# A change to a kernel

A Trainium2 kernel in raw Bass. Each change is traced through the code before it is run; then its result is given, and at the end why.

## The inputs

From the reference program:

~~~python
kernel_name = 'mk_metaformer_d2_conv_nhwc96_4aa879'
~~~

The reference program's inputs, by name, type and shape:

~~~text
x: float32 [16, 64, 64, 96]
L0_conv_W1: float32 [384, 96]
L0_conv_b1: float32 [384]
L0_conv_W2: float32 [96, 384]
L0_conv_b2: float32 [96]
L0_conv_coef: float32 [384, 3]
L0_ffn_W1: float32 [384, 96]
L0_ffn_b1: float32 [384]
L0_ffn_W2: float32 [96, 384]
L0_ffn_b2: float32 [96]
L1_conv_W_in: float32 [384, 96]
L1_conv_conv_w: float32 [192, 3]
L1_conv_conv_b: float32 [192]
L1_conv_W_x: float32 [38, 192]
L1_conv_W_dt: float32 [192, 6]
L1_conv_b_dt: float32 [192]
L1_conv_A_log: float32 [192, 16]
L1_conv_D: float32 [192]
L1_conv_W_out: float32 [96, 192]
L1_ffn_W1: float32 [384, 96]
L1_ffn_b1: float32 [384]
L1_ffn_W2: float32 [96, 384]
L1_ffn_b2: float32 [96]
~~~

## The kernel

This version passes the check below. Parts that the changes do not touch are left out, as marked.

~~~python
from contextlib import ExitStack
import concourse.bass as bass
from concourse import mybir
F32 = mybir.dt.float32
F16 = mybir.dt.float16
BF16 = mybir.dt.bfloat16
E5M2 = mybir.dt.float8e5
ACT = mybir.ActivationFunctionType
ALU = mybir.AluOpType
AX_X = mybir.AxisListType.X
SIDE = 64
C = 96
HID = 384
HB = HID // 128
TOKENS = SIDE * SIDE
BANK = 512
GRID = 100
class Chain:
    def __init__(self, eng, sem):
        self.eng, self.sem, self.base, self.n = eng, sem, 0, 0
    def mark(self, ins):
        ins.then_inc(self.sem, 1)
        self.n += 1
    def wait(self):
        self.eng.wait_ge(self.sem, self.base + self.n)
    def done(self, ins):
        self.mark(ins)
        self.wait()
    def enter(self, i, per):
        self.start = self.base + self.n
        self.per = per
        self.base, self.n = self.start + i * per, 0
    def leave(self, count):
        assert self.n == self.per, (self.n, self.per)
        self.base, self.n = self.start + count * self.per, 0
    def restart(self):
        self.wait()
        self.eng.sem_clear(self.sem)
        self.base = self.n = 0
def conv_layer(nc, x, x_out, w, consts):
    images = x.shape[0]
    PAIRS = images // 2
    STEP_C = 4
    UP_STEPS = C // STEP_C
    GC = 5
    GROUPS = GRID // GC
    GN = GC * GRID
    DN_C = 8
    DN_STEPS = C // DN_C
    PIECES = 4
    ROWS = SIDE // PIECES
    LAST_Q = GROUPS // 2 - 1
    START = GROUPS // 2 - 2 * PIECES
    HALF_H = SIDE // 2
    OUT_STEPS = HALF_H * C // BANK
    EPS = 1e-6
    UP_USES = UP_STEPS // 2
    FINE_USES = GROUPS // 2
    PER_IMAGE = [FINE_USES + OUT_STEPS // 2, FINE_USES, GROUPS, GROUPS, GROUPS,
                 FINE_USES + DN_STEPS // 2, FINE_USES + DN_STEPS // 2, OUT_STEPS // 2]
    FIRST = [UP_USES, UP_USES, 0, 0, 0, 0, 0, 0]
    USES = [first + 2 * per for first, per in zip(FIRST, PER_IMAGE)]
    with ExitStack() as ctx:
        def sb(name, shape, dt=F32):
            return ctx.enter_context(nc.sbuf_tensor("conv_" + name, shape, dt))
        def sem(name):
            return ctx.enter_context(nc.semaphore("conv_" + name))
        ps = ctx.enter_context(nc.psum_tensor("conv_ps", [128, 8, BANK], F32))
        image = sb("image", [128, HALF_H, C])
        raw = sb("raw", [128, SIDE, C])
        normed = sb("normed", [128, C, SIDE])
        squares = sb("squares", [128, ROWS, C])
        wide = sb("wide", [128, GRID, C])
# ... lines 74 to 89 left out
        var_sums = sb("var_sums", [128, SIDE])
        stds = sb("stds", [128, SIDE])
        rstds = sb("rstds", [128, SIDE])
        weights_loaded = sem("weights_loaded")
        const_summed = sem("const_summed")
# ... lines 95 to 98 left out
        raw_loaded = sem("raw_loaded")
        centred = sem("centred")
        squared = sem("squared")
        varied = sem("varied")
        rooted = sem("rooted")
        normed_ready = sem("normed_ready")
        staged_ready = sem("staged_ready")
        slope_ready = sem("slope_ready")
# ... lines 107 to 110 left out
        N_LOADS = 8
        def settle(eng):
            eng.sem_inc(settled, 1)
        def nth(p, k, local):
            return p * USES[k] + local
        def up_use(s):
            return s % 2, s // 2
        def image_use(k, i, local):
            return FIRST[k] + i * PER_IMAGE[k] + local
        def dn_use(i, s):
            k = 5 + s % 2
            return k, image_use(k, i, FINE_USES + s // 2)
        def out_use(i, s):
            return (0, image_use(0, i, FINE_USES + s // 2)) if s % 2 == 0 else (7, image_use(7, i, s // 2))
        def hidden_use(i, q, odd):
            return i * GROUPS + q * 2 + odd
        block = ctx.enter_context(nc.Block())
        @block.sync
        def _(sp):
# ... lines 130 to 132 left out
            sp.dma_start(w1_t[0:C, :], w["w1_t"]).then_inc(weights_loaded, 16)
            sp.dma_start(w1_t[C:C + 1, :], w["b1"].unsqueeze(0)).then_inc(weights_loaded, 16)
            sp.dma_start(w2_t[:], w["w2_t"].rearrange("(j p) c -> p j c", p=128)).then_inc(weights_loaded, 16)
            sp.dma_start(coef[:], w["coef"].rearrange("(j p) k -> p j k", p=128)).then_inc(weights_loaded, 16)
            sp.dma_start(b2_row[:], w["b2"].unsqueeze(0)).then_inc(weights_loaded, 16)
            def load_raw(first):
                for i in range(2):
                    sp.dma_start(raw[64 * i:64 * i + 64, :, :], x[first(i)].rearrange("b h w c -> (b w) h c")
                                 ).then_inc(raw_loaded, 16)
            load_raw(lambda i: slice(i, i + 1))
            sp.wait_ge(const_ready, 1)
            sp.dma_start(narrow[GRID:GRID + 1, :, :], const_row[:].unsqueeze(1).to_broadcast([1, SIDE, C])
                         ).then_inc(const_placed, 16)
            sp.sem_inc(image_stored, 32)
            def halves(t, b):
                return [t[b].rearrange("b (s h) w c -> s (b w) h c", s=2)[s] for s in range(2)]
# ... lines 149 to 171 left out
        def _(dve):
            v = nc.vector
            own = Chain(dve, dve_own)
            for k in (0, 2, 3, 4, 5, 7):
                dve.sem_inc(emptied[k], 1)
            own.mark(v.memset(eps[:], EPS))
            own.done(v.memset(fine[C:C + 1, :, :], 1.0))
            dve.wait_ge(weights_loaded, 16 * N_LOADS)
            dve.wait_ge(const_summed, 1)
            v.tensor_tensor(const_row[:], ps[0:1, 7, 0:C], b2_row[:], ALU.add).then_inc(const_ready, 1)
            def rows_of(t):
                return slice(t * ROWS, (t + 1) * ROWS)
            def centre(p, t):
                rows = rows_of(t)
                if t == 0:
                    dve.wait_ge(raw_loaded, (p + 1) * 32)
                own.done(v.tensor_reduce(sums[:, rows], raw[:, rows, :], AX_X, ALU.add))
                own.done(v.tensor_scalar(means[:, rows], sums[:, rows], 1.0 / C, None, ALU.mult))
                v.tensor_tensor(raw[:, rows, :], raw[:, rows, :],
                                means[:, rows].unsqueeze(2).to_broadcast([128, ROWS, C]),
                                ALU.subtract).then_inc(centred, 1)
            def variance(p, t):
                rows = rows_of(t)
                dve.wait_ge(squared, p * PIECES + t + 1)
                v.tensor_reduce(var_sums[:, rows], squares[:], AX_X, ALU.add).then_inc(varied, 1)
            def scale(p, t):
                rows = rows_of(t)
                dve.wait_ge(rooted, p * PIECES + t + 1)
                own.done(v.reciprocal(rstds[:, rows], stds[:, rows]))
                v.tensor_tensor(normed[:, :, rows].rearrange("w c h -> w h c"), raw[:, rows, :],
                                rstds[:, rows].unsqueeze(2).to_broadcast([128, ROWS, C]),
                                ALU.mult).then_inc(normed_ready, 1)
            def to_fine(p, i, q):
                dve.wait_ge(filled[0], nth(p, 0, image_use(0, i, q)) + 1)
                v.tensor_copy(fine[0:C, 0, :], ps[0:C, 0, 0:GN]).then_inc(emptied[0], 1)
            def polys_of(p, i, q, odd, first=False):
                at = hidden_use(i, q, odd)
                if not first:
                    dve.wait_ge(filled[5 + odd], nth(p, 5 + odd, image_use(5 + odd, i, q)))
                for j in range(HB):
                    dve.wait_ge(slope_ready, (p * 2 * GROUPS + at) * HB + j + 1)
                    v.tensor_tensor(poly[:, odd, j, :], ps[:, 2 + j, 0:GN], slope[:, j, :],
                                    ALU.mult).then_inc(emptied[2 + j], 1)
            def to_mixed(p, i, q):
                dve.wait_ge(filled[5], nth(p, 5, image_use(5, i, q)) + 1)
                v.tensor_copy(mixed[:, :, bass.ds(q * (2 * GC), GC)],
                              ps[0:GRID, 5, 0:GC * C].rearrange("h (w c) -> h c w", w=GC)).then_inc(emptied[5], 1)
            def step(p, i, q):
                to_fine(p, i, q)
                polys_of(p, i, q - 1, 1)
                to_mixed(p, i, q - 1)
                polys_of(p, i, q, 0)
            def body(p, last):
# ... lines 225 to 230 left out
                for i in range(2):
                    to_fine(p, i, 0)
                    polys_of(p, i, 0, 0, True)
                    with_norm = i == 1 and not last
                    with dve.Fori(1, START if with_norm else GROUPS // 2) as q:
                        step(p, i, q)
                    if with_norm:
# ... lines 238 to 263 left out
            with dve.Fori(0, PAIRS - 1) as p:
                own.enter(p, 3 * PIECES)
                body(p, False)
            own.leave(PAIRS - 1)
            body(PAIRS - 1, True)
        @block.scalar
        def _(act):
# ... lines 271 to 274 left out
            def square_of(p, t):
                rows = slice(t * ROWS, (t + 1) * ROWS)
                act.wait_ge(centred, p * PIECES + t + 1)
                s_.activation(squares[:], raw[:, rows, :], ACT.Square).then_inc(squared, 1)
            def root_of(p, t):
                rows = slice(t * ROWS, (t + 1) * ROWS)
                act.wait_ge(varied, p * PIECES + t + 1)
                s_.activation(stds[:, rows], var_sums[:, rows], ACT.Sqrt, bias=eps[:, 0:1],
                              scale=1.0 / C).then_inc(rooted, 1)
            def slopes_of(p, i, q, odd):
                for j in range(HB):
                    act.wait_ge(filled[2 + j], nth(p, 2 + j, hidden_use(i, q, odd)) + 1)
                    s_.activation(slope[:, j, :], ps[:, 2 + j, 0:GN], ACT.Identity, bias=coef[:, j, 1:2],
                                  scale=coef[:, j, 2:3]).then_inc(slope_ready, 1)
            def to_fine(p, i, q):
                act.wait_ge(filled[1], nth(p, 1, image_use(1, i, q)) + 1)
                s_.copy(fine[0:C, 1, :], ps[0:C, 1, 0:GN]).then_inc(emptied[1], 1)
            def to_mixed(p, i, q):
                act.wait_ge(filled[6], nth(p, 6, image_use(6, i, q)) + 1)
                s_.copy(mixed[:, :, bass.ds(q * (2 * GC) + GC, GC)],
                        ps[0:GRID, 6, 0:GC * C].rearrange("h (w c) -> h c w", w=GC)).then_inc(emptied[6], 1)
            def step(p, i, q):
                slopes_of(p, i, q - 1, 1)
                to_fine(p, i, q)
                slopes_of(p, i, q, 0)
                to_mixed(p, i, q - 1)
            def body(p, last):
# ... lines 302 to 307 left out
                for i in range(2):
                    to_fine(p, i, 0)
                    slopes_of(p, i, 0, 0)
                    with_norm = i == 1 and not last
                    with act.Fori(1, START if with_norm else GROUPS // 2) as q:
                        step(p, i, q)
                    if with_norm:
# ... lines 315 to 333 left out
        def _(pool):
            with pool.Fori(0, PAIRS) as p:
                for i in range(2):
                    on = slice(64 * i, 64 * i + 64)
                    with pool.Fori(0, GROUPS // 2) as q:
                        pool.wait_ge(emptied[0], nth(p, 0, UP_USES) + 1)
                        pool.wait_ge(emptied[1], nth(p, 1, UP_USES) + 1)
                        for odd in range(2):
                            pool.wait_ge(filled[odd], nth(p, odd, image_use(odd, i, q)))
                            nc.gpsimd.tensor_copy(staged[on, odd, :, :],
                                                  wide[on, bass.ds(q * (2 * GC) + odd * GC, GC), :]
                                                  ).then_inc(staged_ready, 1)
        @block.tensor
        def _(pe):
# ... lines 348 to 352 left out
            def to_grid(p, i, q, odd):
                on = slice(64 * i, 64 * i + 64)
                pe.wait_ge(staged_ready, (p * 2 + i) * GROUPS + q * 2 + odd + 1)
                pe.wait_ge(emptied[odd], nth(p, odd, image_use(odd, i, q)) + 1)
                for g in range(GC):
                    ins = t.matmul(ps[0:C, odd, g * GRID:(g + 1) * GRID], staged[on, odd, g, :], up_t[on, :],
                                   start=True, stop=True)
                ins.then_inc(filled[odd], 1)
            def hidden(p, i, q, odd):
                pe.wait_ge(emptied[odd], nth(p, odd, image_use(odd, i, q)) + 2)
                for j in range(HB):
                    pe.wait_ge(emptied[2 + j], nth(p, 2 + j, hidden_use(i, q, odd)) + 1)
                    t.matmul(ps[:, 2 + j, 0:GN], w1_t[:, j * 128:(j + 1) * 128], fine[:, odd, :],
                             start=True, stop=True).then_inc(filled[2 + j], 1)
            def mix(p, i, q, odd):
                pe.wait_ge(emptied[4], nth(p, 4, hidden_use(i, q, odd)) + 2)
                pe.wait_ge(emptied[5 + odd], nth(p, 5 + odd, image_use(5 + odd, i, q)) + 1)
                for g in range(GC):
                    for j in range(HB):
                        ins = t.matmul(ps[0:GRID, 5 + odd, g * C:(g + 1) * C], poly[:, odd, j, g * GRID:(g + 1) * GRID],
                                       w2_t[:, j, :], start=j == 0, stop=j == HB - 1)
                ins.then_inc(filled[5 + odd], 1)
            pe.wait_ge(const_ready, 1)
            pe.wait_ge(const_placed, 16)
            with pe.Fori(0, PAIRS) as p:
                pe.wait_ge(normed_ready, (p + 1) * PIECES)
                for s in range(UP_STEPS):
                    k, use = up_use(s)
                    pe.wait_ge(emptied[k], nth(p, k, use) + 1)
                    settle(pe)
                    for g in range(STEP_C):
                        for i in range(2):
                            on = slice(64 * i, 64 * i + 64)
                            ins = t.matmul(ps[on, k, g * GRID:(g + 1) * GRID], normed[on, s * STEP_C + g, :], up_t[on, :],
                                           start=True, stop=True)
                    ins.then_inc(filled[k], 1)
# ... lines 389 to 423 left out
def quantized_mlp(nc, name, x, x_out, w, ident_dram):
    PER = 4
    GROUP = 128 * PER
    tokens = x.shape[0] * TOKENS
    GROUPS = tokens // GROUP
    EPS = 1e-5
    U = 8
    SEED = 2
    T_BANK, H_BANK, O_BANK, STAT_BANK = 0, 2, 5, 7
    x_g = x.rearrange("b h w c -> (b h w) c").rearrange("(g p i) c -> g p i c", p=128, i=PER)
    out_g = x_out.rearrange("b h w c -> (b h w) c").rearrange("(g p i) c -> g p i c", p=128, i=PER)
    with ExitStack() as ctx:
        def sb(label, shape, dt=F32):
            return ctx.enter_context(nc.sbuf_tensor(f"{name}_{label}", shape, dt))
        def sem(label):
            return ctx.enter_context(nc.semaphore(f"{name}_{label}"))
        ps = ctx.enter_context(nc.psum_tensor(f"{name}_ps", [128, 8, BANK], F32))
        tok = sb("tok", [128, U, PER, C])
        normed = sb("normed", [128, 2, PER, C])
        stats = sb("stats", [128, PER, 6])
        moments = ps[:, STAT_BANK, 0:4 * PER].rearrange("p (s i k) -> p s i k", s=2, i=PER)
        rstds = ps[:, STAT_BANK, 4 * PER:5 * PER]
        stds = sb("stds", [128, 2, PER])
        x_q = sb("x_q", [C, 2, GROUP], E5M2)
        h_16 = sb("h_16", [128, 2, HB, GROUP], F16)
# ... lines 449 to 466 left out
        loaded = [sem(f"tokens{s}_loaded") for s in range(U)]
        stored = [sem("even_stored"), sem("odd_stored")]
        moments_ready = sem("moments_ready")
        stds_ready = sem("stds_ready")
        normed_ready = sem("normed_ready")
        transposed = sem("transposed")
        xq_ready = sem("xq_ready")
        hidden_ready = sem("hidden_ready")
        h16_ready = sem("h16_ready")
        hq_ready = sem("hq_ready")
        out_ready = sem("out_ready")
        o16_ready = sem("o16_ready")
        y16_ready = sem("y16_ready")
        result_ready = sem("result_ready")
        dve_own = sem("dve_own")
        block = ctx.enter_context(nc.Block())
        def over_steps(eng, step):
            for g in range(U):
                step(0, g, g)
            with eng.Fori(1, GROUPS // U - 1) as q:
                for k in range(U):
                    step(q, k, None)
            for g in range(GROUPS - U, GROUPS + 3):
                step(0, g, g)
        def has(g, lag):
            return g is None or 0 <= g - lag < GROUPS
        @block.sync
        def _(sp):
            for to, of in ((w1_f[:], w["w1_t"]), (w2_f[:], w["w2_t"].rearrange("(j p) c -> p j c", p=128)),
                           (b1_f[:], w["b1"].rearrange("(j p) -> p j", p=128)),
                           (b2_f[:], w["b2"].partition_broadcast(128)), (ident[:], ident_dram)):
                sp.dma_start(to, of, allow_slow_non_contiguous=True).then_inc(weights_loaded, 16)
            def load(q, k):
                g, s = q * U + k, k % U
                sp.dma_start(tok[:, s, :, :], x_g[bass.ds(g, 1)].rearrange("g p i c -> (g p) i c")).then_inc(loaded[s], 16)
            def store(q, k):
                g, s = q * U + k, k % U
                sp.wait_ge(result_ready, g + 1 + SEED)
                sp.dma_start(out_g[bass.ds(g, 1)].rearrange("g p i c -> (g p) i c"), tok[:, s, :, :]).then_inc(stored[s % 2], 16)
            def before():
                for k in range(U):
                    load(0, k)
            def body(q, k):
                store(q, k)
                sp.wait_ge(stored[(k - 1) % 2], (q * (U // 2) + (k + 1) // 2) * 16)
                load(q, k + U - 1)
            before()
            store(0, 0)
            last = GROUPS - U
            turns = last // U
            with sp.Fori(0, turns) as q:
                for k in range(1, U + 1):
                    body(q, k)
            for k in range(1, 1 + last % U):
                body(turns, k)
            for g in range(last + 1, GROUPS):
                store(0, g)
            for s in range(2):
                sp.wait_ge(stored[s], GROUPS // 2 * 16)
        @block.vector
        def _(dve):
            v = nc.vector
            own = Chain(dve, dve_own)
            own.mark(v.memset(eps[:], EPS))
            dve.sem_inc(hq_ready, SEED)
            dve.wait_ge(weights_loaded, 5 * 16)
            v.tensor_copy(w1_q[:], w1_f[:], saturate=False).then_inc(weights_ready, 1)
            v.tensor_copy(w2_q[:], w2_f[:], saturate=False).then_inc(weights_ready, 1)
            own.mark(v.tensor_copy(b1_8[:], b1_f[:], saturate=False))
            own.done(v.tensor_copy(b2_8[:], b2_f[:], saturate=False))
            own.mark(v.tensor_copy(b1_q[:], b1_8[:]))
            v.tensor_copy(b2_q[:], b2_8[:]).then_inc(weights_ready, 1)
            own.wait()
            def statistics(q, k):
                g, s = q * U + k, k % U
                dve.wait_ge(loaded[s], (q + k // U + 1) * 16)
                for i in range(PER):
                    own.mark(v.bn_stats(stats[:, i, :], tok[:, s, i, :]))
                own.wait()
                for i in range(PER):
                    ins = v.bn_aggr(moments[:, s % 2, i, :], stats[:, i, :])
                    own.mark(ins) if i < PER - 1 else ins.then_inc(moments_ready, 1)
                dve.wait_ge(moments_ready, g + 1)
            def normalize(q, k):
                g, s = q * U + k, k % U
                dve.wait_ge(stds_ready, g + 1)
                own.done(v.reciprocal(rstds[:], stds[:, s % 2, :]))
                for i in range(PER):
                    ins = v.scalar_tensor_tensor(normed[:, s % 2, i, :], tok[:, s, i, :], moments[:, s % 2, i, 0:1],
                                                 rstds[:, i:i + 1].to_broadcast([128, C]), ALU.subtract, ALU.mult)
                    own.mark(ins) if i < PER - 1 else ins.then_inc(normed_ready, 1)
            def relu(q, k):
                g, s = q * U + k, k % U
                dve.wait_ge(h16_ready, (g + 1) * HB)
                dve.wait_ge(hq_ready, g + SEED)
                for j in range(HB):
                    own.mark(v.tensor_scalar(r_16[:, j, :], h_16[:, s % 2, j, :], b1_q[:, j:j + 1], 0.0, ALU.add, ALU.max))
                own.wait()
                dve.wait_ge(o16_ready, g + 1)
                v.tensor_copy(h_q[:, s % 2, :, :], r_16[:], saturate=False).then_inc(hq_ready, 1)
            for g in range(2):
                statistics(0, g)
                normalize(0, g)
                own.restart()
            def step(q, k, g):
                own.restart()
                if has(g, -2):
                    statistics(q, k + 2)
                if has(g, 1):
                    relu(q, k - 1)
                if has(g, -2):
                    normalize(q, k + 2)
            over_steps(dve, step)
        @block.scalar
        def _(act):
            s_ = nc.scalar
            def root(q, k):
                g, s = q * U + k, k % U
                act.wait_ge(moments_ready, g + 1)
                s_.activation(stds[:, s % 2, :], moments[:, s % 2, :, 1], ACT.Sqrt, bias=eps[:, 0:1]).then_inc(stds_ready, 1)
            def to_h16(q, k, j):
                g = q * U + k
                if j == 0:
                    act.wait_ge(hq_ready, g + 1)
                act.wait_ge(hidden_ready, g * HB + j + 1)
                s_.copy(h_16[:, k % 2, j, :], ps[:, H_BANK + j, :]).then_inc(h16_ready, 1)
            def quantize(q, k):
                s = k % U
                s_.activation(x_q[:, s % 2, :], ps[0:C, T_BANK + s % 2, :], ACT.Copy, saturate=False).then_inc(xq_ready, 1)
            def to_o16(q, k):
                g, s = q * U + k, k % U
                act.wait_ge(y16_ready, g + 1)
                act.wait_ge(out_ready, g + 1)
                s_.copy(o_16[:, s % 2, :, :], ps[:, O_BANK + s % 2, 0:PER * C].rearrange("p (i c) -> p i c", i=PER)
                        ).then_inc(o16_ready, 1)
            act.sem_inc(o16_ready, SEED)
            root(0, 0)
            root(0, 1)
            act.wait_ge(transposed, 1)
            quantize(0, 0)
            def step(q, k, g):
                if has(g, -2):
                    root(q, k + 2)
                if has(g, 0):
                    to_h16(q, k, 0)
                    if has(g, -1):
                        quantize(q, k + 1)
                    to_h16(q, k, 1)
                    to_h16(q, k, 2)
                if has(g, 2):
                    to_o16(q, k - 2)
            over_steps(act, step)
        @block.gpsimd
        def _(pool):
            def add(q, k):
                g, s = q * U + k, k % U
                pool.wait_ge(o16_ready, g + 1 + SEED)
                pool.wait_ge(result_ready, g + 1)
                nc.gpsimd.tensor_tensor(y_16[:, s % 2, :, :], o_16[:, s % 2, :, :],
                                        b2_q[:].unsqueeze(1).to_broadcast([128, PER, C]), ALU.add).then_inc(y16_ready, 1)
                pool.wait_ge(y16_ready, g + 1 + SEED)
                nc.gpsimd.tensor_tensor(tok[:, s, :, :], tok[:, s, :, :], y_16[:, s % 2, :, :],
                                        ALU.add).then_inc(result_ready, 1)
            pool.sem_inc(result_ready, SEED)
            pool.sem_inc(y16_ready, SEED)
            pool.wait_ge(weights_ready, 3)
            with pool.Fori(0, GROUPS // U) as q:
                for k in range(U):
                    add(q, k)
        @block.tensor
        def _(pe):
            t = nc.tensor
            def transpose(q, k):
                s = k % U
                for i in range(PER):
                    ins = t.transpose(ps[0:C, T_BANK + s % 2, i * 128:(i + 1) * 128], normed[:, s % 2, i, :], ident[:])
                ins.then_inc(transposed, 1)
            def first(q, k):
                s = k % U
                for j in range(HB):
                    t.matmul(ps[:, H_BANK + j, :], w1_q[:, j * 128:(j + 1) * 128], x_q[:, s % 2, :],
                             start=True, stop=True).then_inc(hidden_ready, 1)
            def second(q, k):
                s = k % U
                for i in range(PER):
                    for j in range(HB):
                        ins = t.matmul(ps[:, O_BANK + s % 2, i * C:(i + 1) * C], h_q[:, s % 2, j, i * 128:(i + 1) * 128],
                                       w2_q[:, j, :], start=j == 0, stop=j == HB - 1)
                ins.then_inc(out_ready, 1)
            pe.wait_ge(weights_loaded, 5 * 16)
            pe.wait_ge(weights_ready, 3)
            pe.wait_ge(normed_ready, 1)
            transpose(0, 0)
            def step(q, k, g):
# ... lines 661 to 667 left out
                if has(g, -1):
                    pe.wait_ge(normed_ready, at + 2)
                    transpose(q, k + 1)
                if has(g, 0):
# ... lines 672 to 677 left out
def mamba_layer(nc, x, x_out, w, ident_dram, bc_rows):
    images = x.shape[0]
    PAIRS = images // 2
    T = BANK
    CHUNKS = TOKENS // T
    PER = T // 128
    D = 192
    JB = D // 64
    N = 16
    R = 6
    TAPS = 3
    HALO = TAPS - 1
    EPS = 1e-6
    COUNT = PAIRS * CHUNKS
    SLOTS = 4
    IN_ORDER = (0, 3, 1, 4, 2, 5)
    STATES = 8
    C_SLOTS = 4
    DVE_J = 2
    SPREADS = 4 * 16
    SEED = 2
# ... lines 699 to 701 left out
    with ExitStack() as ctx:
        def sb(label, shape, dt=F32):
            return ctx.enter_context(nc.sbuf_tensor(f"mamba_{label}", shape, dt))
        def sem(label):
            return ctx.enter_context(nc.semaphore(f"mamba_{label}"))
        ps = ctx.enter_context(nc.psum_tensor("mamba_ps", [128, 8, BANK], F32))
        B_BANK, DECAY_BANK, BANK_7 = 3, 4, 7
        tok = sb("tok", [128, SLOTS, 2, PER, C])
        normed = sb("normed", [128, 2, PER, C])
        stats = sb("stats", [128, 2 * PER, 6])
        moments = sb("moments", [128, 2 * PER, 2])
        var_eps = sb("var_eps", [128, 2 * PER])
        log_var = sb("log_var", [128, 2 * PER])
        guess = sb("guess", [128, 2 * PER])
        newton = sb("newton", [128, 2 * PER])
        rstds = sb("rstds", [128, 2 * PER])
        shift = sb("shift", [128, 2 * PER])
        u_t = sb("u_t", [C, 2, HALO + T])
# ... lines 720 to 763 left out
        rstds_ready = sem("rstds_ready")
        normed_ready = sem("normed_ready")
        transposed = sem("transposed")
        tail_saved = sem("tail_saved")
# ... lines 768 to 816 left out
        LOADED = 16 * len(loads)
        block = ctx.enter_context(nc.Block())
        def fresh(n):
            return (n % CHUNKS + CHUNKS - 1) // CHUNKS
        def over_chunks(eng, body, tail=1):
            body(0, True, False)
            with eng.Fori(1, COUNT - tail) as n:
                body(n, False, False)
            for n in range(COUNT - tail, COUNT):
                body(n, False, n == COUNT - 1)
        def slot(tile, k, count):
            return tile[:, bass.ds(k % count, 1)]
        def wait_past(eng, sem, value):
            if not isinstance(value, int) or value > 0:
                eng.wait_ge(sem, value)
        def settle(eng):
            eng.sem_inc(settled, 1)
        def spread_of(m, b, what):
            return spread[:, bass.ds(m % 2, 1), b, what, :, :].rearrange("p s j t -> p (s j) t")
        @block.sync
        def _(sp):
# ... lines 838 to 840 left out
            def address(n, b):
                return bass.ds(n + n // CHUNKS * CHUNKS + b * CHUNKS, 1)
            def load(n):
                for b in range(2):
                    sp.dma_start(slot(tok, n, SLOTS)[:, :, b, :, :], x_c[address(n, b)]
                                 .rearrange("g p i c -> p g i c")).then_inc(tokens_loaded, 16)
            def store(n):
                sp.wait_ge(result_ready, n * 2 + 2 + SEED)
                for b in range(2):
                    sp.dma_start(out_c[address(n, b)].rearrange("g p i c -> p g i c"),
                                 slot(tok, n, SLOTS)[:, :, b, :, :]).then_inc(stored, 16)
            def store_bc(m):
                sp.wait_ge(dbc_ready, m + 1)
                sp.dma_start(bc_rows[bass.ds(m % 2, 1)].rearrange("s r t -> (s r) t"), dbc[0:4 * N, :]
                             ).then_inc(bc_stored, 16)
            def row_of(m, i, first, q):
                at = first + i % 2 * N + i // 2 * 2 + q
                return bc_rows[bass.ds(m % 2, 1)].rearrange("s r t -> (s r) t")[at:at + 1, :].to_broadcast([64, T])
            def load_b(m, i):
                for q in range(2):
                    sp.dma_start(b_all[64 * q:64 * q + 64, i % C_SLOTS, :], row_of(m, i, 0, q)
                                 ).then_inc(b_loaded[i % C_SLOTS], 16)
            def load_c(m, i):
                for q in range(2):
                    sp.dma_start(c_all[64 * q:64 * q + 64, i % C_SLOTS, :], row_of(m, i, 2 * N, q)
                                 ).then_inc(c_loaded[i % C_SLOTS], 16)
            def spread_out(m, j):
                sp.wait_ge(delta_ready, m * JB + j + 1)
                sp.wait_ge(dx_ready, m * JB + j + 1)
                for b in range(2):
                    for q in range(2):
                        sp.dma_start(spread[64 * q:64 * q + 64, bass.ds(m % 2, 1), b, :, j, :]
                                     .rearrange("p s a t -> p (s a) t"),
                                     raw[64 * b:64 * b + 64, :, j, :]).then_inc(spread_loaded[j], 16)
# ... lines 875 to 917 left out
        def _(dve):
# ... lines 919 to 927 left out
            for j in range(JB):
                v.tensor_scalar(d_diag[:, j, :], ident[:], d_skip[:, j:j + 1], None, ALU.mult).then_inc(weights_ready, 1)
            for k in range(TAPS):
                v.tensor_tensor(w_taps[:, k, :], w_in[:, 0:D], conv_w[:, k, :], ALU.mult).then_inc(weights_ready, 1)
            dve.wait_ge(a_ready, 1)
            for q in range(2):
                on = slice(64 * q, 64 * q + 64)
                v.tensor_scalar(a_neg[on, :, :], a_exp[on, :, :].rearrange("p j (h q) -> p q j h", q=2)[:, q],
                                -1.0, None, ALU.mult).then_inc(weights_ready, 1)
            dve.wait_ge(weights_ready, 2 + JB + TAPS)
            def tokens_of(m):
                return slot(tok, m, SLOTS).rearrange("p s b i c -> p (s b i) c")
            def statistics(m):
                dve.wait_ge(tokens_loaded, (m + 1) * 32)
                for i in range(2 * PER):
                    ins = v.bn_stats(stats[:, i, :], tokens_of(m)[:, i, :])
                ins.then_inc(stats_ready, 1)
                dve.wait_ge(stats_ready, m + 1)
                settle(dve)
                for i in range(2 * PER):
                    ins = v.bn_aggr(moments[:, i, :], stats[:, i, :])
                ins.then_inc(moments_ready, 1)
            def inflow_of(n, i):
                u = n * N + i
                if i == 0:
                    for j in range(DVE_J):
                        dve.wait_ge(spread_loaded[j], (n + 1) * SPREADS)
                wait_past(dve, state_ready, (u - 1) * JB)
                dve.wait_ge(b_copied, u + 1)
                v.tensor_tensor(inflow[:, i % 2, 0:DVE_J, :], spread_of(n, i % 2, 1)[:, 0:DVE_J, :],
                                ps[:, B_BANK, :].unsqueeze(1).to_broadcast([128, DVE_J, T]),
                                ALU.mult).then_inc(inflow_ready, 1)
            def scan(n, i, prepare):
                u = n * N + i
                wait_past(dve, part_summed, (u - STATES) // 2 + 1 if isinstance(u, int)
                          else n * (N // 2) + (i - STATES) // 2 + 1)
                dve.wait_ge(decay_ready, u + 1)
                dve.wait_ge(inflow_ready, u + 1)
                for j in range(JB):
# ... lines 967 to 971 left out
                    v.tensor_tensor_scan(state[:, i % STATES, j, :], ps[:, DECAY_BANK + j, :], inflow[:, i % 2, j, :],
                                         start, ALU.mult, ALU.add).then_inc(state_ready, 1)
            def to_dx(m, j):
                dve.wait_ge(delta_ready, m * JB + j + 1)
                v.tensor_tensor(raw[:, 1, j, :], ps[:, BANK_7, :], xc[:, j, :], ALU.mult).then_inc(dx_ready, 1)
            def to_gated(n):
                dve.wait_ge(gate_ready, n + 1)
                dve.wait_ge(part_summed, (n + 1) * (N // 2))
                v.tensor_tensor(gated[:], ps[:, 0:JB, :], slot(gate, n, 2).rearrange("p s j t -> p (s j) t"),
                                ALU.mult).then_inc(gated_ready, 1)
            def to_result(n, half):
                dve.wait_ge(projected, n * 2 + half + 1)
                out = slot(tok, n, SLOTS)[:, :, :, 2 * half:2 * half + 2, :].rearrange("p s b i c -> p (s b) i c")
                v.tensor_tensor(out, out, ps[:, BANK_7, 0:4 * C].rearrange("p (i b c) -> p b i c", i=2, b=2),
                                ALU.add).then_inc(result_ready, 1)
# ... lines 987 to 1011 left out
        def _(act):
# ... lines 1013 to 1016 left out
            def guess_root(m):
                act.wait_ge(var_ready, m + 1)
                s_.activation(log_var[:], var_eps[:], ACT.Ln).then_inc(log_var_ready, 1)
                act.wait_ge(log_var_ready, m + 1)
                s_.activation(guess[:], log_var[:], ACT.Exp, scale=-0.5).then_inc(guess_ready, 1)
            def normalize(m):
                act.wait_ge(rstds_ready, m + 1)
                wait_past(act, transposed, m * 2)
                settle(act)
                tokens = slot(tok, m, SLOTS).rearrange("p s b i c -> p (s b i) c")
                for i in range(2 * PER):
                    ins = s_.activation(normed[:].rearrange("p b i c -> p (b i) c")[:, i, :], tokens[:, i, :],
                                        ACT.Identity, bias=shift[:, i:i + 1], scale=rstds[:, i:i + 1])
                ins.then_inc(normed_ready, 1)
            def to_u(m, b):
                act.wait_ge(transposed, m * 2 + b + 1)
                if b == 0:
                    s_.copy(u_tail[:, 1, :, :], u_t[:, :, T:T + HALO]).then_inc(tail_saved, 1)
                    act.wait_ge(tail_saved, m + 1)
                    s_.copy(u_t[:, :, 0:HALO], u_tail[:, bass.ds(fresh(m), 1), :, :].rearrange("c s b h -> c (s b) h"))
                s_.copy(u_t[:, b, HALO:HALO + T].rearrange("c (p i) -> c i p", i=PER),
                        ps[0:C, BANK_7, :].rearrange("c (i p) -> c i p", i=PER)).then_inc(u_ready[b], 1)
            def to_raw(m, at):
                act.wait_ge(raw_summed, m * 2 * JB + at + 1)
                k = IN_ORDER[at]
                bias = conv_b[:, k:k + 1] if k < JB else 0.0
                s_.activation(raw[:, k // JB, k % JB, :], ps[:, BANK_7, :], ACT.Identity, bias=bias).then_inc(raw_read, 1)
            def silus(m):
                act.wait_ge(raw_read, (m + 1) * 2 * JB)
                wait_past(act, skipped, m)
                s_.activation(xc[:], raw[:, 0, :, :], ACT.Silu).then_inc(xc_ready, 1)
                s_.activation(slot(gate, m, 2).rearrange("p s j t -> p (s j) t"), raw[:, 1, :, :], ACT.Silu
                              ).then_inc(gate_ready, 1)
                nc.scalar.preload_act_table_set("natural_log_exp_and_others")
            def to_dbc(m):
                act.wait_ge(dbc_summed, m + 1)
                s_.copy(dbc[:], ps[0:4 * N + 2 * R, BANK_7, :]).then_inc(dbc_ready, 1)
            def to_v(m, j):
                if j == 0:
                    act.wait_ge(gate_ready, m + 1)
                act.wait_ge(v_summed, m * JB + j + 1)
                s_.activation(pos[:, j, :], ps[:, BANK_7, :], ACT.Relu, bias=b_dt[:, j:j + 1])
                s_.activation(logs[:, j, :], ps[:, BANK_7, :], ACT.Abs, bias=b_dt[:, j:j + 1]).then_inc(v_read, 1)
            def to_e(m, js, count):
                act.wait_ge(v_read, m * JB + js.stop)
                s_.activation(e[:, js, :], logs[:, js, :], ACT.Exp, scale=-1.0).then_inc(e_ready, 1)
            def to_log(m, js, count):
                act.wait_ge(e_ready, m * 2 + count)
                s_.activation(logs[:, js, :], e[:, js, :], ACT.Ln, bias=1.0)
                s_.activation(back[:, js, :], e[:, js, :], ACT.Identity, bias=1.0).then_inc(one_ready, 1)
            def to_back(m, js, count):
                act.wait_ge(one_ready, m * 2 + count)
                s_.activation(back[:, js, :], back[:, js, :], ACT.Identity, bias=1.0, scale=-1.0).then_inc(terms_ready, 1)
            def to_delta(m, j):
                act.wait_ge(delta_summed, m * JB + j + 1)
                s_.copy(pos[:, j, :], ps[:, BANK_7, :]).then_inc(delta_ready, 1)
            def copy_b(n, i):
                u = n * N + i
                act.wait_ge(b_loaded[i % C_SLOTS], (n * (N // C_SLOTS) + i // C_SLOTS + 1) * 32)
                wait_past(act, inflow_ready, u)
                s_.copy(ps[:, B_BANK, :], b_all[:, i % C_SLOTS, :]).then_inc(b_copied, 1)
            def decay_of(n, i):
                u = n * N + i
                for j in range(JB):
                    if i == 0:
                        act.wait_ge(spread_loaded[j], (n + 1) * SPREADS)
                        settle(act)
                    if j != 1:
                        wait_past(act, state_ready, (u - 1) * JB + max(2, j + 1))
                        settle(act)
                    ins = s_.activation(ps[:, DECAY_BANK + j, :], spread_of(n, i % 2, 0)[:, j, :],
                                        ACT.Exp, scale=a_neg[:, j, i // 2:i // 2 + 1])
                ins.then_inc(decay_ready, 1)
# ... lines 1090 to 1171 left out
        def _(pool):
# ... lines 1173 to 1175 left out
            def variances(m):
                pool.wait_ge(moments_ready, m + 1)
                settle(pool)
                g_.tensor_scalar(var_eps[:], moments[:, :, 1], 1.0, EPS, ALU.mult, ALU.add).then_inc(var_ready, 1)
            def refine(m):
                pool.wait_ge(guess_ready, m + 1)
                steps = m * 5 + 1
                g_.tensor_tensor(newton[:], guess[:], guess[:], ALU.mult).then_inc(newton_ready, 1)
                pool.wait_ge(newton_ready, steps + 1)
                g_.tensor_tensor(newton[:], newton[:], var_eps[:], ALU.mult).then_inc(newton_ready, 1)
                pool.wait_ge(newton_ready, steps + 2)
                settle(pool)
                g_.tensor_scalar(newton[:], newton[:], 0.5, -1.5, ALU.mult, ALU.add).then_inc(newton_ready, 1)
                pool.wait_ge(newton_ready, steps + 3)
                g_.tensor_tensor(newton[:], newton[:], guess[:], ALU.mult).then_inc(newton_ready, 1)
                pool.wait_ge(newton_ready, steps + 4)
                settle(pool)
                g_.tensor_scalar(rstds[:], newton[:], -1.0, 0.0, ALU.mult, ALU.add).then_inc(newton_ready, 1)
                g_.tensor_tensor(shift[:], moments[:, :, 0], newton[:], ALU.mult).then_inc(rstds_ready, 1)
            def inflow_of(n, i):
                u = n * N + i
                if i < 2:
                    pool.wait_ge(spread_loaded[DVE_J], (n + 1) * SPREADS)
                pool.wait_ge(b_loaded[i % C_SLOTS], (n * (N // C_SLOTS) + i // C_SLOTS + 1) * 32)
                settle(pool)
                g_.tensor_tensor(inflow[:, i % 2, DVE_J:JB, :].rearrange("p j t -> p (j t)"),
                                 spread_of(n, i % 2, 1)[:, DVE_J, :], b_all[:, i % C_SLOTS, :],
                                 ALU.mult).then_inc(inflow_2_ready, 1)
            variances(0)
            refine(0)
# ... lines 1206 to 1209 left out
            def body(n, first, last):
                more = not (isinstance(n, int) and n + 2 >= COUNT)
                for i in range(N):
                    u = n * N + i
                    pool.wait_ge(state_ready, (u + 1) * JB)
                    g_.tensor_tensor(carry[:, 1, i, :], state[:, i % STATES, :, T - 1], ones[:],
                                     ALU.mult).then_inc(carry_saved, 1)
                    pool.wait_ge(carry_saved, u + 1)
                    settle(pool)
                    pool.wait_ge(c_loaded[i % C_SLOTS], (n * (N // C_SLOTS) + i // C_SLOTS + 1) * 32)
                    g_.tensor_tensor(state[:, i % STATES, :, :], state[:, i % STATES, :, :],
                                     c_all[:, i % C_SLOTS, :].unsqueeze(1).to_broadcast([128, JB, T]),
                                     ALU.mult).then_inc(part_ready, 1)
                    if i < N - 2:
                        inflow_of(n, i + 2)
# ... lines 1225 to 1232 left out
        def _(pe):
            t = nc.tensor
            pe.wait_ge(weights_ready, 2 + JB + TAPS)
            def transpose(m, b):
                if b == 0:
                    pe.wait_ge(normed_ready, m + 1)
                    if not (isinstance(m, int) and m <= 2):
                        pe.wait_ge(result_ready, m * 2 - 2)
                    wait_past(pe, delta_ready, m * JB)
                    wait_past(pe, dx_ready, m * JB)
                else:
                    pe.wait_ge(u_ready[0], m + 1)
                for i in range(PER):
                    ins = t.transpose(ps[0:C, BANK_7, i * 128:(i + 1) * 128], normed[:, b, i, :], ident[:])
                ins.then_inc(transposed, 1)
            def project_in(m, at):
                k = IN_ORDER[at]
                if at == 0:
                    pe.wait_ge(u_ready[0], m + 1)
                    pe.wait_ge(u_ready[1], m + 1)
                else:
                    pe.wait_ge(raw_read, m * 2 * JB + at)
                j = k % JB
                for b in range(2):
                    rows = slice(64 * b, 64 * b + 64)
                    if k < JB:
                        for tap in range(TAPS):
                            ins = t.matmul(ps[rows, BANK_7, :], w_taps[:, tap, j * 64:(j + 1) * 64],
                                           u_t[:, b, tap:tap + T], start=tap == 0, stop=tap == TAPS - 1)
                    else:
                        ins = t.matmul(ps[rows, BANK_7, :], w_in[:, D + j * 64:D + (j + 1) * 64],
                                       u_t[:, b, HALO:HALO + T], start=True, stop=True)
                ins.then_inc(raw_summed, 1)
            def project_dbc(m):
                pe.wait_ge(xc_ready, m + 1)
                pe.wait_ge(raw_read, (m + 1) * 2 * JB)
                for j in range(JB):
                    ins = t.matmul(ps[0:4 * N + 2 * R, BANK_7, :], w_x[:, j, :], xc[:, j, :],
                                   start=j == 0, stop=j == JB - 1)
                ins.then_inc(dbc_summed, 1)
            def project_v(m, j):
                if j == 0:
                    pe.wait_ge(dbc_ready, m + 1)
                else:
                    pe.wait_ge(v_read, m * JB + j)
                t.matmul(ps[:, BANK_7, :], w_dt[4 * N:4 * N + 2 * R, j, :], dbc[4 * N:4 * N + 2 * R, :],
                         start=True, stop=True).then_inc(v_summed, 1)
            def sum_delta(m, j):
                pe.wait_ge(terms_ready, m * 2 + min(j, 1) + 1)
                if j == 0:
                    pe.wait_ge(v_read, (m + 1) * JB)
                else:
                    pe.wait_ge(delta_ready, m * JB + j)
                    pe.wait_ge(dx_ready, m * JB + j)
                for at, term in enumerate((pos, logs, e, back)):
                    ins = t.matmul(ps[:, BANK_7, :], ident[:], term[:, j, :], start=at == 0, stop=at == 3)
                ins.then_inc(delta_summed, 1)
            def skip(n):
                wait_past(pe, gated_ready, n)
                for j in range(JB):
                    ins = t.matmul(ps[:, j, :], d_diag[:, j, :], xc[:, j, :], start=True, stop=False)
                ins.then_inc(skipped, 1)
            def accumulate(n, pair):
                pe.wait_ge(part_ready, n * N + pair * 2 + 2)
                for j in range(JB):
                    for b in range(2):
                        ins = t.matmul(ps[64 * b:64 * b + 64, j, :], fold[:], state[:, (pair * 2 + b) % STATES, j, :],
                                       start=False, stop=pair == N // 2 - 1)
                ins.then_inc(part_summed, 1)
            def project_out(n, half):
                pe.wait_ge(gated_ready, n + 1)
                for i in range(2):
                    for j in range(JB):
                        ins = t.matmul(ps[:, BANK_7, i * 2 * C:(i + 1) * 2 * C],
                                       gated[:, j, :].rearrange("d (p i) -> d i p", i=PER)[:, 2 * half + i, :],
                                       w_out[:, j, :], start=j == 0, stop=j == JB - 1)
                ins.then_inc(projected, 1)
# ... lines 1310 to 1321 left out
            def body(n, first, last):
                more = not (isinstance(n, int) and n + 2 >= COUNT)
                for i in range(N):
# ... lines 1325 to 1348 left out
                    if i == 8 and not first:
                        if last:
                            pe.wait_ge(result_ready, n * 2)
                        else:
                            pe.wait_ge(v_read, (n + 2) * JB)
                        project_out(n - 1, 0)
# ... lines 1355 to 1360 left out
                    if i == 12 and not first:
                        if last:
                            pe.wait_ge(result_ready, n * 2 + 1)
                        else:
                            pe.wait_ge(delta_ready, (n + 2) * JB)
                            pe.wait_ge(dx_ready, (n + 2) * JB)
# ... lines 1367 to 1380 left out
def kernel(**inputs):
# ... lines 1382 to 1386 left out
    def given(name, a):
        a = np.ascontiguousarray(a)
        arrays["in_" + name] = a
        return nc.dram_tensor("in_" + name, a.shape, mybir.dt.from_np(a.dtype), kind="ExternalInput").ap()
# ... lines 1391 to 1402 left out
    def mlp(layer):
        a = {k: np.asarray(inputs[f"L{layer}_ffn_{k}"]) for k in ("W1", "b1", "W2", "b2")}
        return {"w1_t": given(f"mlp{layer}_w1_t", a["W1"].T), "b1": given(f"mlp{layer}_b1", a["b1"]),
                "w2_t": given(f"mlp{layer}_w2_t", a["W2"].T), "b2": given(f"mlp{layer}_b2", a["b2"])}
# ... lines 1407 to 1410 left out
    for key, name in names.items():
        a = np.asarray(inputs["L1_conv_" + name])
        mamba[key] = given("mamba_" + key, a.T if key.endswith("_t") and key != "b_dt" else a)
    ident = given("ident", np.eye(128, dtype=np.float32))
    mid = [nc.dram_tensor(f"x{i}", tuple(x.shape), F32, kind="Internal").ap() for i in (1, 2, 3)]
    bc_rows = nc.dram_tensor("bc_rows", (2, 64, BANK), F32, kind="Internal").ap()
    out = nc.dram_tensor("out", tuple(x.shape), F32, kind="ExternalOutput").ap()
# ... lines 1418 to 1423 left out
~~~

## The check

Each version is built for the chip and then run in the instruction-level simulator with its race detector on. The run must end, and the outputs must be finite and agree with the reference within bounds. A version can fail by a data race, a semaphore race, a deadlock, NaN or inf, wrong values, a read of memory that it has not written, or a refusal by the build. The simulator fills memory that was never written with NaN and refuses most reads of bytes that still belong to an earlier tile. The race detector takes semaphore waits and drains, with what follows from them, as order. Queue order serves between TensorE's matmuls and transposes, except in the row-tile case below; on another engine it does not order a compute instruction's write after an earlier compute instruction's read, whatever the distance. It also counts as data races, when nothing orders them, two engines on one PSUM bank and 32-partition quadrant, reads included; two matmuls from different row tiles of one tiling mode into one bank and quadrant; and two Pool instructions in which different Q7 cores both read or both write the same 16 partitions, the cores being counted from each operand's start partition. A wait on an engine's compute instruction covers its earlier compute instructions. Most reads of SBUF or PSUM bytes last written under another tensor's name are refused, padding included.

## Change 1, to the kernel above

~~~diff
--- before.py
+++ after.py
@@ -549,12 +549,13 @@
                 dve.wait_ge(moments_ready, g + 1)
             def normalize(q, k):
                 g, s = q * U + k, k % U
+                centred = v.tensor_tensor(normed[:, s % 2, :, :], tok[:, s, :, :],
+                                          moments[:, s % 2, :, 0].unsqueeze(2).to_broadcast([128, PER, C]), ALU.subtract)
+                own.mark(centred)
                 dve.wait_ge(stds_ready, g + 1)
                 own.done(v.reciprocal(rstds[:], stds[:, s % 2, :]))
-                for i in range(PER):
-                    ins = v.scalar_tensor_tensor(normed[:, s % 2, i, :], tok[:, s, i, :], moments[:, s % 2, i, 0:1],
-                                                 rstds[:, i:i + 1].to_broadcast([128, C]), ALU.subtract, ALU.mult)
-                    own.mark(ins) if i < PER - 1 else ins.then_inc(normed_ready, 1)
+                v.tensor_tensor(normed[:, s % 2, :, :], normed[:, s % 2, :, :],
+                                rstds.unsqueeze(2).to_broadcast([128, PER, C]), ALU.mult).then_inc(normed_ready, 1)
             def relu(q, k):
                 g, s = q * U + k, k % U
                 dve.wait_ge(h16_ready, (g + 1) * HB)
~~~

### Trace

1. The diff has one hunk, in `quantized_mlp`'s DVE `normalize`.
   - Added before the stds wait: `centred`, a [128, 4, 96] subtract that reads `tok` slot s and `moments[:, s % 2, :, 0]` (PSUM bank 7), writes `normed` slot s % 2, and marks `dve_own`.
   - Removed: four `scalar_tensor_tensor` per group, three of them marked on `own` and the last on `normed_ready`.
   - Added after the reciprocal: one in-place multiply of `normed` by `rstds` (bank 7), which increments `normed_ready`.

2. Shapes and legality. `moments` is [128, 2, 4, 4] over columns 0..31. The index `[:, s % 2, :, 0]` gives [128, 4], and unsqueeze with broadcast gives [128, 4, 96], matching `tok[:, s]`. `rstds` covers columns 16..19 of the bank by its own definition, `4 * PER:5 * PER`. With PER = 4, `moments` is `0:4 * PER` = 16 columns split s=2, i=4, so k = 2, which corrects the sizes just given: `moments` is [128, 2, 4, 2] over columns 0..15. It does not overlap `rstds`. Index 0 is the mean and index 1 the variance. Each new tensor_tensor has one PSUM input and one SBUF input, within the Trainium skill's PSUM limit of one PSUM tensor input for VectorE. The output is SBUF. `rstds` is already an access pattern, and `.unsqueeze` is used on such patterns elsewhere.

3. Semaphore counts. Per call, `own` previously got 1 for the reciprocal plus 3; now it gets 1 for `centred` and 1 for the reciprocal. `own.done` waits for base + n, which includes `centred`. `restart` waits for the current n and then clears, so no fixed constant is upset. `normed_ready` still rises by 1 per group, so PE's `at + 2` is unchanged.

4. Is the multiply ordered after `centred` and the reciprocal? The `own.done(v.reciprocal(...))` wait covers both marks, so the read of `normed` and the read of `rstds` follow completed writes. The multiply rewrites the bytes it reads elementwise at matching positions. The arithmetic is still (x - mean) * rstd.

5. Does the early write of `normed` overrun a transpose? For group k+2 the slot was last read by transpose(k). From the second step on, DVE has already run `relu(q, k - 1)`, which waits for `h16_ready` at k * HB. ACT issues quantize(k) between to_h16(k-1, 0) and to_h16(k-1, 1), and to read its transpose correctly quantize(k) must follow that transpose. The PE lines that give this order are partly left out, so the point is not settled from them. For groups 0 and 1 no earlier reader exists.

6. What did the removed placement protect? Formerly every read of `moments` in `normalize` came after `dve.wait_ge(stds_ready, g + 1)`. ACT's `root` is `act.wait_ge(moments_ready, g + 1)` followed by an activation that reads `moments[:, s % 2, :, 1]`, also in bank 7, and increments `stds_ready`. `centred` now sits in front of the stds wait. Does anything else order it against `root`?

7. First trip, g = 0. `statistics(0, 0)` finishes with `dve.wait_ge(moments_ready, 1)`. DVE then issues `centred`, reading bank 7 on all 128 partitions. ACT, at `root(0, 0)`, is released by the same `moments_ready` = 1 and reads bank 7 on all 128 partitions. DVE's next wait on ACT comes after `centred`. ACT waits for nothing that `centred` signals, since its mark goes to `dve_own`, on which only DVE waits. The two reads are unordered.

8. Middle trip, step k = 4: `statistics` for 6, `relu` for 3, `normalize` for 6. Could `relu` hide the problem? It waits for `h16_ready` 4 * HB and `o16_ready` 4, which is group 1's copy after the seed of 2. ACT produces both before or within its step 3, while root(6) opens its step 4. Neither wait covers root(6), so the pair stays open there too. In the last trips, up to group GROUPS - 1, the form is the same.

9. Does it count when both are reads at different columns? The Trainium skill's PSUM page says that a ScalarE read with a VectorE read on one bank and 32-partition quadrant raises a collision, even at disjoint columns. The check also counts reads by two engines. All four quadrants of bank 7 are shared here.

10. Weighing: the bank 7 overlap between `centred` and `root` has no ordering on any schedule and appears in group 0. The values themselves would be right, and nothing new can block. The forecast is a PSUM bank conflict reported as a data race.

Verdict before the run: it fails with a data race (chance of passing: 4 in 100).

### Result

The version failed with a data race.

~~~text
PsumBankConflict: PSUM bank conflict (core 0): Activation READ(mlp0_ps) and the earlier DVE READ(mlp0_ps) both use PSUM bank 7, partitions 0-31, and nothing orders them: the earlier instruction is DVE instruction #1779 and engine Activation is only synchronized with DVE instructions through #1778.
Prior Instruction I-3264 : DVE TensorTensor wait:S[mlp0_moments_ready]>=1 out=[dt.float32@mlp0_normed_set:[[768, 128], [1, 384]]] in=[dt.float32@mlp0_tok_set:[[3072, 128], [1, 384]], dt.float32@mlp0_ps_set+3584:[[4096, 128], [2, 4], [0, 96]]] op=AluOpType.subtract  update:S[mlp0_dve_own]++1
Current Instruction I-3944 : ACT Activation wait:S[mlp0_moments_ready]>=1 out=[dt.float32@mlp0_stds_set:[[8, 128], [1, 4]]] in=[dt.float32@mlp0_ps_set+3585:[[4096, 128], [2, 4]], dt.float32@mlp0_eps_set:[[1, 128], [1, 1]], 1, 0] func=ActivationFunctionType.Sqrt  update:S[mlp0_stds_ready]++1
~~~

## Trying a fix

Steps 6 and 7 found it: DVE #1779 is `centred`, reading bank 7 after `moments_ready` >= 1; ACT's `root` reads there, synchronized only through #1778. The repair must put `centred` after the `stds_ready` wait, since `root` increments that semaphore.

~~~diff
--- before.py
+++ after.py
@@ -550,8 +550,8 @@
             def normalize(q, k):
                 g, s = q * U + k, k % U
+                dve.wait_ge(stds_ready, g + 1)
                 centred = v.tensor_tensor(normed[:, s % 2, :, :], tok[:, s, :, :],
                                           moments[:, s % 2, :, 0].unsqueeze(2).to_broadcast([128, PER, C]), ALU.subtract)
                 own.mark(centred)
-                dve.wait_ge(stds_ready, g + 1)
                 own.done(v.reciprocal(rstds[:], stds[:, s % 2, :]))
                 v.tensor_tensor(normed[:, s % 2, :, :], normed[:, s % 2, :, :],
~~~

With the wait first, `root` of the same group has finished before any read of bank 7 in `normalize`, and the next `root` needs a later `moments_ready`. The two wide instructions stay and no count moves. `own.done` still covers `centred` before the multiply. The remaining risk is the reuse of `normed` against the transpose two groups earlier, but its first write again follows the same wait as in the passing kernel. Chance of passing: 93 in 100.

The patched version passed the check.

The run confirms that the order now suffices for the check; the patched version was not run on a chip. The patch cures the fault and keeps both wide instructions. It gives up the overlap of the subtract with `root`. "The repair must put `centred` after the `stds_ready` wait" is too strong: making `root` wait for a count that `centred` increments would also order the two reads.

## Why change 1 failed

The rule is in the Trainium skill's PSUM page and in the check: two engines on one bank and quadrant conflict unless something orders them, reads and disjoint columns included.

In the passing kernel, every `moments` read in `normalize` followed the `stds_ready` wait, which `root` satisfies on completion.

A chip is exposed too. The skill page measured ScalarE-read with VectorE-read as raising `PSUM_COLLISION`, mostly with wrong data. How often these two short reads would meet is not run.

The trace in hindsight. The forecast was right. Step 7 decided it with the shared release, and step 9 supplied the read-against-read rule.

One false statement: step 2 opens with "[128, 2, 4, 4] over columns 0..31". The true shape is [128, 2, 4, 2] over columns 0..15, as the same step then corrects; the message's offset 3585 = 7 * 512 + 1 and step [2, 4] agree. Nothing later used the wrong figure.

Step 5 rests on left-out PE lines and stayed open. The patched version keeps both writes of `normed` after the `stds_ready` wait, so its pass does not settle the earlier placement.

To carry over. When a read of PSUM is moved ahead of a semaphore wait, check whether that wait also kept another engine's access to the same bank and quadrant away, even if both accesses are reads of different columns.
